# Two-layer graph network: summed edge messages, then relational attention, layer-normalised

A Trainium2 kernel in Tile, and a series of changes to it. Each change is traced through the code, then its result is given.

Edges are handled in 196 groups of up to two runs of 512, each run adding into a window of 96 destination nodes. Layer 0 (`sum0`, `finish0`) gathers source rows, forms messages on TensorE and adds them into `xa`; layer 1 (`sum1`, `finish1`, `scale1`) keeps a running maximum in `top` and weighted sums in `acc`. The functions are generators, and the calls `group`, `node` and `scaled` fix the order in which their steps are issued, so that several groups are in flight. 106 slots from group 90 on finish 125-node tiles whose sums are complete; `slot_row` names each slot's tile, computed from the lowest destinations of the later groups. Tile supplies the waits and gives slots in the pools, while `psc` holds one PSUM bank throughout.

## The inputs

The reference program's inputs, by name, type and shape:

~~~text
x: float32 [12500, 64]
src: int32 [200000]
dst: int32 [200000]
edge_attr_32: float32 [200000, 32]
edge_type_8: int32 [200000]
L0_gnn_u: float32 [16, 32]
L0_gnn_W1: float32 [192, 64]
L0_gnn_b1: float32 [64]
L0_gnn_W2: float32 [160, 64]
L0_gnn_b2: float32 [64]
L1_gnn_fc_weight: float32 [8, 64, 64]
L1_gnn_attn_weight: float32 [8, 128, 1]
~~~

## The kernel

This version passes the check below.

~~~python
from contextlib import ExitStack
import concourse.bass as bass
import concourse.tile as tile
from concourse import mybir
from concourse._compat import with_exitstack
from concourse.bass import ds
from concourse.ap import dram_disjoint_views
from concourse.masks import make_identity
F32 = mybir.dt.float32
BF16 = mybir.dt.bfloat16
I32 = mybir.dt.int32
AF = mybir.ActivationFunctionType
OP = mybir.AluOpType
AX = mybir.AxisListType
ENG = mybir.EngineType
PSUM = bass.MemoryType.PSUM
N, E, D, DE, NR = 12500, 200000, 64, 32, 8
P = 125
EC = 128
NT = N // P
KS = 4
RE = KS * EC
S = 2
K = S * KS
RQ = 4
NCE = -(-E // EC)
NRE = -(-NCE // KS)
NRUN = -(-NRE // RQ) * RQ
NC = NRUN * KS
NG = -(-NRE // S)
W = 96
NWIN = (N + W - 1) // W
GX = 5
FIRST = 90
NSL = NG - FIRST
LAST = 6
NPT, JT, JQ = 5, 20, 4
NP = 128 * JT
MID = 3
NTAB = NPT * NP
NQ1 = 4
Q = 3 * NR + 1
C = D + 1
EPS = 1e-5
@with_exitstack
def gnn_kernel(ctx: ExitStack, tc, x, xT, xP, src, dstp, dst, et, eaT, u, W1, b1, W2, b2, fc, aw, out):
    nc = tc.nc
    consts = ctx.enter_context(tc.tile_pool(name="consts", bufs=1))
    keep = ctx.enter_context(tc.tile_pool(name="keep", bufs=1))
    dram = ctx.enter_context(tc.tile_pool(name="dram", bufs=1, space=bass.MemoryType.DRAM))
    fixed = ctx.enter_context(tc.tile_pool(name="fixed", bufs=1, space=PSUM))
    a_tab = dram.tile([NTAB, D], F32, name="a_tab")
    b_tab = dram.tile([NTAB, D], F32, name="b_tab")
    z_tab = dram.tile([N * NR, D + 1], F32, name="z_tab")
    d_tab = dram.tile([N + W, Q], BF16, name="d_tab")
    x1_tab = dram.tile([N, D], F32, name="x1_tab")
    bases = dram.tile([3, NRUN], F32, name="bases")
    rel_tab = dram.tile([NRUN, RE], BF16, name="rel_tab")
    views = {"z": z_tab, "d": d_tab, "x1": x1_tab, "out": out}
    views = {name: [*dram_disjoint_views(t[:, :], LAST), t[:, :]] for name, t in views.items()}
    def place(name, i=None):
        return views[name][max(-1, i - NG + LAST) if i is not None else -1]
    def gather(to, table, idx, chunks):
        for k in range(chunks):
            nc.gpsimd.indirect_dma_start(
                out=to[:, k, :], out_offset=None, in_=table[:, :],
                in_offset=bass.IndirectOffsetOnAxis(ap=idx[:, k:k + 1], axis=0))
        if chunks < to.shape[1]:
            nc.gpsimd.memset(to[:, chunks:, :], 0.0)
    nodes = ctx.enter_context(ExitStack())
    npool = nodes.enter_context(tc.tile_pool(name="nodes", bufs=1))
    xa = npool.tile([2 * D, NTAB], F32, name="xa")
    bpool = nodes.enter_context(tc.tile_pool(name="sources", bufs=12))
    def rows_of(table, idx, n, chunks):
        bg = bpool.tile([EC, n * KS, D], F32, name="bg")
        gather(bg, table, idx, chunks)
        return bg
    with (
        tc.tile_pool(name="pre", bufs=1) as pre,
        tc.tile_pool(name="pre_ps", bufs=1, space=PSUM) as pps,
        tc.manual_schedule(),
    ):
        NQ = NRUN // RQ
        part = [slice(k * NP, (k + 1) * NP) for k in range(NPT)]
        half = [slice(k * NP // 2, (k + 1) * NP // 2) for k in range(NPT)]
        src_h = keep.tile([EC, GX * K], I32, name="src_h")
        nc.sync.dma_start(src_h, src[:, :GX * K])
        w1x = consts.tile([2 * D, 2, D], F32, name="w1x")
        for h in range(2):
            nc.scalar.dma_start(w1x[h * D:(h + 1) * D], W1[0:2 * D, :].rearrange("(s i) o -> i s o", s=2))
        u0 = consts.tile([DE, 1], F32, name="u0")
        nc.scalar.dma_start(u0, u[0:1, :].rearrange("o c -> c o"))
        w1u = consts.tile([DE, D], F32, name="w1u")
        nc.scalar.dma_start(w1u, W1[2 * D + DE:, :])
        c1 = consts.tile([128, D], F32, name="c1")
        nc.scalar.dma_start(c1, b1.partition_broadcast(128))
        dg = pre.tile([NQ, RQ, RE], I32, name="dg")
        nc.sync.dma_start(dg, dst.rearrange("(q r) e -> q r e", r=RQ))
        for k in range(NPT):
            (nc.scalar if k == 0 or k % 2 else nc.sync).dma_start(xa[:, half[k]], xP[:, half[k]])
        w2u = consts.tile([DE, D], F32, name="w2u")
        nc.sync.dma_start(w2u, W2[2 * D:, :])
        c2 = consts.tile([P, D], F32, name="c2")
        nc.sync.dma_start(c2, b2.partition_broadcast(P))
        w1e = consts.tile([128, D], F32, name="w1e")
        nc.sync.dma_start(w1e[W:, :], W1[2 * D:2 * D + DE, :])
        dst_i = keep.tile([EC, NC], I32, name="dst_i")
        nc.sync.dma_start(dst_i, dstp)
        src_i = keep.tile([EC, NC], I32, name="src_i")
        nc.sync.dma_start(src_i, src)
        ident = consts.tile([128, 128], F32, name="ident")
        make_identity(nc, ident)
        none = consts.tile([128, 1], F32, name="none")
        nc.vector.memset(none, 0.0)
        iota = consts.tile([128, 128], F32, name="iota")
        nc.gpsimd.iota(iota, pattern=[[1, 128]], base=0, channel_multiplier=0,
                       allow_small_or_imprecise_dtypes=True)
        iota_p = consts.tile([128, 1], F32, name="iota_p")
        nc.gpsimd.iota(iota_p, pattern=[[0, 1]], base=0, channel_multiplier=1,
                       allow_small_or_imprecise_dtypes=True)
        steps = consts.tile([128, NWIN], F32, name="steps")
        nc.gpsimd.iota(steps, pattern=[[W, NWIN]], base=0, channel_multiplier=0,
                       allow_small_or_imprecise_dtypes=True)
        firsts = consts.tile([P, NT], F32, name="firsts")
        nc.gpsimd.iota(firsts, pattern=[[P, NT]], base=0, channel_multiplier=0,
                       allow_small_or_imprecise_dtypes=True)
        paces = consts.tile([1, NSL], F32, name="paces")
        nc.gpsimd.iota(paces, pattern=[[P, NSL]], base=0, channel_multiplier=0,
                       allow_small_or_imprecise_dtypes=True)
        own_rows = [rows_of(x, src_h[:, g * K:(g + 1) * K], S, K) for g in range(GX)]
        eps = consts.tile([P, 1], F32, name="eps")
        nc.vector.memset(eps, EPS)
        one_f = consts.tile([1, 1], F32, name="one_f")
        nc.vector.memset(one_f, 1.0)
        ones_row = consts.tile([1, W], BF16, name="ones_row")
        nc.vector.memset(ones_row, 1.0)
        dqs = []
        for j in range(2):
            t = keep.tile([P, Q], BF16, name=f"dq{j}")
            nc.vector.memset(t[:, 3 * NR:], 1.0)
            dqs.append(t)
        zero_q = pre.tile([W, Q], BF16, name="zero_q")
        nc.vector.memset(zero_q, 0.0)
        lo = [pre.tile([1, 2 * NG], F32, name=f"lo{i}") for i in range(2)]
        for t in lo:
            nc.vector.memset(t, float(N))
        up = [pre.tile([1, 2 * NSL], F32, name=f"up{i}") for i in range(2)]
        for t in up:
            nc.vector.memset(t, float(P))
        nc.sync.dma_start(d_tab[N:, :], zero_q)
        minus_p = consts.tile([128, 1], F32, name="minus_p")
        nc.vector.tensor_scalar_mul(minus_p, iota_p, -1.0)
        psc = fixed.tile([128, 512], F32, name="psc")
        nc.vector.tensor_copy(psc[:, :W], iota[:, :W])
        iota_n, iota_r = psc[:EC, :W], psc[:EC, :NR]
        def common(c, wu):
            n = c.shape[0]
            ps = pps.tile([128, D], F32, name="ps_c", tag="ps_ab0", bufs=3)
            nc.tensor.matmul(ps[:n], u0.to_broadcast([DE, n]), wu, start=True, stop=True)
            nc.vector.tensor_add(c, c, ps[:n])
        low = pre.tile([NQ, RQ], F32, name="low")
        nc.vector.tensor_reduce(low, dg, AX.X, OP.min)
        nc.sync.dma_start(bases[0].rearrange("(q r) -> q r", r=RQ), low)
        base_b = keep.tile([EC, NRUN], F32, name="base_b")
        nc.sync.dma_start(base_b, bases[0].partition_broadcast(EC))
        dr = pre.tile([NQ, RQ, RE], BF16, name="dr")
        nc.vector.tensor_sub(dr, dg, low.unsqueeze(2).to_broadcast([NQ, RQ, RE]))
        nc.sync.dma_start(rel_tab.rearrange("(q r) e -> q r e", r=RQ), dr)
        high = pre.tile([NQ, RQ], F32, name="high")
        nc.vector.tensor_reduce(high, dg, AX.X, OP.max)
        nc.vector.tensor_sub(high, high, low)
        past = pre.tile([NQ, RQ, NWIN], F32, name="past")
        nc.vector.tensor_tensor(past, steps[:NQ, None, :].to_broadcast([NQ, RQ, NWIN]),
                                high.unsqueeze(2).to_broadcast([NQ, RQ, NWIN]), OP.is_le)
        count = pre.tile([NQ, RQ], F32, name="count")
        nc.vector.tensor_reduce(count, past, AX.X, OP.add)
        nc.sync.dma_start(bases[1].rearrange("(q r) -> q r", r=RQ), count)
        begun = pre.tile([NQ, RQ, NT], F32, name="begun")
        nc.vector.tensor_tensor(begun, firsts[:NQ, None, :].to_broadcast([NQ, RQ, NT]),
                                low.unsqueeze(2).to_broadcast([NQ, RQ, NT]), OP.is_le)
        at = pre.tile([NQ, RQ], F32, name="at")
        nc.vector.tensor_reduce(at, begun, AX.X, OP.add)
        nc.vector.tensor_scalar(at, at, -1.0, float(P), OP.add, OP.mult)
        nc.sync.dma_start(bases[2].rearrange("(q r) -> q r", r=RQ), at)
        both = pre.tile([1, 3, NRUN], F32, name="both")
        nc.sync.dma_start(both, bases.rearrange("(o s) r -> o s r", o=1))
        common(c1, w1u)
        def tables(k):
            b_k = pre.tile([128, JT, D], F32, name="b_s", bufs=3)
            a_k = pre.tile([128, JT, D], F32, name="a_s", bufs=3)
            for i in range(0, JT // 2, JQ):
                n = min(JQ, JT // 2 - i)
                ps = [pps.tile([128, JQ, 2, D], F32, name=f"ps_ab{h}", bufs=3) for h in range(2)]
                for j in range(n):
                    at = k * NP // 2 + (i + j) * 128
                    for h in range(2):
                        rows = slice(h * D, (h + 1) * D)
                        nc.tensor.matmul(ps[h][:, j, :, :], xa[rows, at:at + 128], w1x[rows, :, :], start=True, stop=True)
                for h in range(2):
                    mine = slice(2 * i + h, 2 * (i + n), 2)
                    nc.scalar.copy(b_k[:, mine, :], ps[h][:, :n, 1, :])
                    nc.vector.tensor_add(a_k[:, mine, :], ps[h][:, :n, 0, :], c1[:, None, :].to_broadcast([128, n, D]))
            nc.scalar.dma_start(b_tab[part[k], :].rearrange("(p j) d -> p j d", j=JT), b_k)
            nc.sync.dma_start(a_tab[part[k], :].rearrange("(p j) d -> p j d", j=JT), a_k)
            nc.scalar.copy(xa[D:, half[k]], none[D:].to_broadcast([D, NP // 2]))
            nc.scalar.copy(xa[D:, half[NPT - 1].stop:][:, half[k]], none[D:].to_broadcast([D, NP // 2]))
        for k in range(MID):
            tables(k)
        aws = []
        for j in range(4):
            t = npool.tile([128, S, D], F32, name=f"aw{j}")
            nc.scalar.copy(t[W:, :, :], w1e[W:, None, :].to_broadcast([DE, S, D]))
            aws.append(t)
        et_i = keep.tile([EC, NC], I32, name="et_i")
        w2x = consts.tile([2 * D, D], F32, name="w2x")
        fcw = consts.tile([2 * D, NR, D], F32, name="fcw")
        wsd = consts.tile([D, 2, NR], F32, name="wsd")
        awb = consts.tile([D, 2, NR, D], F32, name="awb")
        loads = [(et_i, et), (w2x, W2[0:2 * D, :]), *((fcw[h * D:(h + 1) * D], fc.rearrange("r i o -> i r o")) for h in range(2))]
        loads += [(awb[:, s, :, :], aw[:, s * D:(s + 1) * D].partition_broadcast(D)) for s in range(2)]
        loads += [(xa[:D, p:p + 2500], xT[:, p:p + 2500]) for p in range(0, N, 2500)]
        rel = keep.tile([EC, NC], F32, name="rel")
        nc.vector.tensor_sub(
            rel.rearrange("p (r k) -> p r k", k=KS), dst_i.rearrange("p (r k) -> p r k", k=KS),
            base_b.unsqueeze(2).to_broadcast([EC, NRUN, KS]))
        row_i = keep.tile([EC, NC], I32, name="row_i")
        def later():
            nc.vector.scalar_tensor_tensor(row_i, src_i, float(NR), et_i, OP.mult, OP.add)
            for s in range(2):
                nc.vector.tensor_mul(awb[:, s, :, :], awb[:, s, :, :], fcw[:D])
                nc.vector.tensor_reduce(wsd[:, s, :], awb[:, s, :, :], AX.X, OP.add)
        base_row = keep.tile([1, NRUN], I32, name="base_row")
        count_row = keep.tile([1, NRUN], I32, name="count_row")
        rest = keep.tile([1, 1], I32, name="rest")
        slot_row = keep.tile([1, NSL], I32, name="slot_row")
        nc.vector.tensor_copy(base_row, both[:, 0, :])
        nc.vector.tensor_copy(count_row, both[:, 1, :])
        more = pre.tile([1, 1], F32, name="more")
        nc.vector.tensor_reduce(more, both[:, 1, :], AX.X, OP.max)
        one = pre.tile([1, 1], F32, name="one")
        nc.vector.tensor_scalar(one, more, 1.5, None, OP.is_lt)
        nc.vector.tensor_reduce(lo[0][:, :NG - 1], both[:, 2, S:].rearrange("o (g s) -> o g s", s=S), AX.X, OP.min)
        step = 1
        while step < NG:
            nc.vector.tensor_tensor(lo[1][:, :NG], lo[0][:, :NG], lo[0][:, step:step + NG], OP.min)
            lo.reverse()
            step *= 2
        nc.vector.scalar_tensor_tensor(up[0][:, NSL:], lo[0][:, FIRST:NG], one, paces, OP.mult, OP.subtract)
        step = 1
        while step < NSL:
            nc.vector.tensor_tensor(up[1][:, NSL:], up[0][:, NSL:], up[0][:, NSL - step:2 * NSL - step], OP.min)
            up.reverse()
            step *= 2
        done = pre.tile([1, NSL], F32, name="done")
        nc.vector.scalar_tensor_tensor(done, up[0][:, NSL:], float(P), paces, OP.min, OP.add)
        nc.vector.tensor_scalar(rest, done[:, NSL - 1:], float(N), None, OP.is_lt)
        nc.vector.tensor_scalar(slot_row, done, -float(P), 0.0, OP.add, OP.max)
        for k in range(MID, NPT):
            tables(k)
        common(c2, w2u)
    def window_of(row, at, *engines):
        return nc.values_load(row[0:1, at], engines=engines, min_val=0, max_val=N - 1,
                              skip_runtime_bounds_check_because="a destination, so a node")
    def values(row, engine, most):
        return list(nc.values_load_multi_w_load_instructions(
            row, engines=[engine], min_val=0, max_val=most,
            skip_runtime_bounds_check_because="each is of a node")[1])
    def any_left():
        return nc.values_load(rest[0:1, 0:1], min_val=0, max_val=1)
    def anew(edges, node):
        with tc.For_i(0, NRUN) as r:
            n = nc.values_load(count_row[0:1, ds(r, 1)], min_val=1, max_val=NWIN)
            with tc.For_i(0, n) as w:
                edges(r, w)
        with tc.For_i(0, N, P) as n0:
            node(nc.s_assert_within(n0, 0, N - P, skip_runtime_bounds_check_because="the first node of a tile"))
    def spread(psum, row, n):
        if row.shape[0] == W:
            return row
        ps = psum.tile([W, n, 512], F32, name="ps_row")
        for s in range(n):
            nc.tensor.matmul(ps[:, s, :RE], ones_row, row[:, s, :], start=True, stop=True)
        return ps[:, :, :RE]
    def choose(work, rel_of, n, bufs=2):
        oh = work.tile([EC, n * KS, W], F32, name="oh", bufs=bufs)
        nc.vector.tensor_tensor(oh, iota_n[:, None, :].to_broadcast([EC, n * KS, W]),
                                rel_of.unsqueeze(2).to_broadcast([EC, n * KS, W]), OP.is_equal)
        return oh
    def further(work, r, w):
        chunks = ds(r * KS, KS)
        idx = work.tile([EC, KS], I32, name="x_idx")
        nc.vector.tensor_copy(idx, src_i[:, chunks])
        rl = work.tile([EC, KS], F32, name="x_rel")
        nc.vector.tensor_scalar(rl, dst_i[:, chunks], base_b[:, ds(r, 1)], None, OP.subtract)
        nc.vector.tensor_scalar(rl, rl, steps[:, ds(w, 1)], None, OP.subtract)
        row_i = work.tile([1, RE], I32, name="x_row_i")
        nc.sync.dma_start(row_i, dst[ds(r, 1), :])
        nc.vector.tensor_scalar(row_i, row_i, base_b[0:1, ds(r, 1)], None, OP.subtract)
        row = work.tile([1, 1, RE], BF16, name="x_row")
        nc.vector.tensor_scalar(row[:, 0, :], row_i, steps[0:1, ds(w, 1)], None, OP.subtract)
        base = nc.s_assert_within(
            window_of(base_row, ds(r, 1), ENG.DVE, ENG.SP, ENG.Activation) + w * W, 0, N - 1,
            skip_runtime_bounds_check_because="the window holds a destination of the run")
        return idx, rl, row, base
    def sum0(work, psum, n, raw, bg_of, rel_of, row_of, ea_of, wins_of, aw_t, xa=xa):
        row = row_of()
        cb = work.tile([128, n, RE], F32, name="cb", bufs=4)
        nc.sync.dma_start(cb[W:, :, :], ea_of.rearrange("r c e -> c r e"))
        for s, b in enumerate(wins_of(ENG.SP)):
            nc.sync.dma_start(aw_t[:W, s, :], a_tab[ds(b, W), :])
        bg = bg_of()
        yield
        ps_row = spread(psum, row, n)
        if raw:
            bT = work.tile([D, n, RE], F32, name="bT", bufs=3)
            turned = psum.tile([D, n, KS, EC], F32, name="turned")
            for s in range(n):
                for i in range(KS):
                    nc.tensor.transpose(turned[:, s, i, :], bg[:, s * KS + i, :], ident)
                nc.scalar.copy(bT[:, s, :], turned[:, s, :, :].rearrange("d i e -> d (i e)"))
        yield
        nc.vector.tensor_scalar(cb[:W, :, :], ps_row, iota_p[:W], None, OP.is_equal)
        yield
        pm = psum.tile([EC, n * KS, D], F32, name="pm")
        for k in range(n * KS):
            s, i = divmod(k, KS)
            nc.tensor.matmul(pm[:, k, :], cb[:, s, i * EC:(i + 1) * EC], aw_t[:, s, :], start=True, stop=not raw)
            if raw:
                nc.tensor.matmul(pm[:, k, :], bT[:, s, i * EC:(i + 1) * EC], w1x[:D, 1, :], start=False, stop=True)
        oh = choose(work, rel_of, n)
        yield
        msg = work.tile([EC, n * KS, D], F32, name="msg")
        if raw:
            nc.scalar.activation(msg, pm, AF.Relu)
        else:
            nc.vector.tensor_add(msg, pm, bg)
            nc.scalar.activation(msg, msg, AF.Relu)
        yield
        pa = psum.tile([128, n, W], F32, name="pa")
        for k in range(n * KS):
            s, i = divmod(k, KS)
            nc.tensor.matmul(pa[D:, s, :], msg[:, k, :], oh[:, k, :], start=(i == 0), stop=(i == KS - 1))
        yield
        wins = wins_of(ENG.DVE)
        yield
        for s, b in enumerate(wins):
            mine = xa[D:, ds(b, W)]
            nc.vector.tensor_add(mine, mine, pa[D:, s, :])
    def parts(work, v, to, shape):
        rest = work.tile(shape, F32, name="rest")
        nc.vector.tensor_copy(to(0), v)
        nc.vector.tensor_sub(rest, v, to(0))
        nc.vector.tensor_copy(to(1), rest)
        nc.vector.tensor_sub(to(2), rest, to(1))
    def finish0(work, psum, n0_of, dq, xa=xa, i=None, bank="pz"):
        at = n0_of(ENG.SP)
        xn = work.tile([P, D], F32, name="xn", bufs=6)
        nc.sync.dma_start(xn, x[ds(at, P), :])
        yield
        n0 = n0_of(ENG.DVE)
        yield
        xs = work.tile([2 * D, P], F32, name="xs")
        nc.vector.tensor_copy(xs, xa[:, ds(n0, P)])
        yield
        po = psum.tile([P, D], F32, name="po")
        nc.tensor.matmul(po, xs, w2x, start=True, stop=True)
        yield
        y = work.tile([P, D], F32, name="y")
        nc.vector.tensor_add(y, po, c2)
        nc.vector.scalar_tensor_tensor(y, y, 0.0, xn, OP.max, OP.add)
        st = work.tile([P, nc.vector.BN_STATS_DIM], F32, name="ln_st")
        nc.vector.bn_stats(out=st, in_=y)
        mv = work.tile([P, nc.vector.BN_AGGR_DIM], F32, name="ln_mv")
        nc.vector.bn_aggr(out=mv, in_=st)
        v = work.tile([P, 1], F32, name="ln_v1")
        nc.scalar.activation(v, mv[:, 1:2], AF.Sqrt, bias=eps)
        yield
        nc.vector.reciprocal(v, v)
        x1 = work.tile([P, 2, D], F32, name="x1")
        nc.vector.tensor_scalar(x1, y[:, None, :].to_broadcast([P, 2, D]), mv[:, 0:1], v, OP.subtract, OP.mult)
        nc.sync.dma_start(place("x1", i)[ds(at, P), :], x1[:, 0, :])
        yield
        pz = psum.tile([128, 2, 512], F32, name=bank)
        px = pz[:, 1, 256:256 + P]
        nc.tensor.transpose(px, x1.rearrange("p h d -> p (h d)"), ident[:P, :P])
        yield
        x1T = work.tile([2 * D, P], F32, name="x1T")
        nc.vector.tensor_copy(x1T, px)
        yield
        for h in range(2):
            rows = slice(h * D, (h + 1) * D)
            nc.tensor.matmul(pz[:P, h, :256], x1T[rows], fcw[rows, h * NR // 2:(h + 1) * NR // 2, :], start=True, stop=True)
        yield
        pw = psum.tile([P, D], F32, name="pw")
        nc.tensor.matmul(pw[:, :2 * NR], x1T[:D], wsd.rearrange("d s r -> d (s r)"), start=True, stop=True)
        yield
        z = work.tile([P, NR, D + 1], F32, name="z", bufs=3)
        nc.scalar.copy(z[:, :, :D].rearrange("p (h r) d -> p h r d", h=2),
                       pz[:P, :, :256].rearrange("p h (r d) -> p h r d", d=D))
        nc.vector.tensor_copy(z[:, :, D], pw[:, :NR])
        nc.sync.dma_start(
            place("z", i)[ds(at * NR, P * NR), :].rearrange("(p r) c -> p (r c)", r=NR),
            z.rearrange("p r c -> p (r c)"))
        parts(work, pw[:, NR:2 * NR], lambda i: dq[:, i * NR:(i + 1) * NR], [P, NR])
        nc.sync.dma_start(place("d", i)[ds(at, P), :], dq)
    def slot(i):
        return lambda engine: nc.values_load(
            slot_row[0:1, i - FIRST:i - FIRST + 1], engines=[engine], min_val=0, max_val=N - P,
            skip_runtime_bounds_check_because="the first node of a tile")
    def span(g):
        n = min(S, NRE - g * S)
        return n, min(n * KS, NCE - g * K), slice(g * K, g * K + n * KS)
    def row_load(work, g):
        def load():
            n = span(g)[0]
            row = work.tile([W, n, RE], BF16, name="row", bufs=4)
            nc.sync.dma_start(row.rearrange("p s e -> p (s e)"),
                              rel_tab[g * S:g * S + n, :].rearrange("s e -> (s e)").partition_broadcast(W))
            return row
        return load
    def wins_load(g):
        return lambda engine: values(base_row[0:1, g * S:g * S + span(g)[0]], engine, N - 1)
    def all_of(pieces):
        for _ in pieces:
            pass
    class Banks:
        def __init__(self, pool, tags={}, **bufs):
            self.pool, self.tags, self.bufs = pool, tags, bufs
        def tile(self, shape, dt, name):
            return self.pool.tile(shape, dt, name=name, tag=self.tags.get(name, name), bufs=self.bufs.get(name, 1))
    groups, slots = {}, {}
    def group(g):
        if 0 <= g < NG:
            next(groups[g], None)
    def node(i):
        if i in slots:
            next(slots[i], None)
    def in_order(pieces):
        for piece in pieces.split():
            {"g": group, "n": node, "s": scaled}[piece[0]](NG + int(piece[1:]))
    def scaled(i):
        next(scales[i], None)
    with (
        tc.tile_pool(name="l0", bufs=2) as work,
        tc.tile_pool(name="l0_ps", bufs=1, space=PSUM) as pool,
        tc.manual_schedule(),
    ):
        psum = Banks(pool, {"po": "small", "pw": "small", "turned": "pz"})
        for i in range(-3, NG - 2):
            g = i + 3
            if g < NG:
                n, chunks, c = span(g)
                bg_of = (lambda g=g: own_rows[g]) if g < GX else (
                    lambda c=c, n=n, chunks=chunks: rows_of(b_tab, src_i[:, c], n, chunks))
                groups[g] = sum0(work, psum, n, g < GX, bg_of, rel[:, c], row_load(work, g),
                                 eaT[g * S:g * S + n], wins_load(g), aws[g % 4])
            if FIRST <= g < NG:
                slots[g] = finish0(work, psum, slot(g), dqs[g % 2], i=g, bank="ps_row" if g == NG - 1 else "pz")
            group(i + 3)
            if i >= 2 and loads:
                nc.scalar.dma_start(*loads.pop(0))
            if i == 20:
                later()
            node(i + 3)
            node(i - 2)
            group(i)
            node(i - 1)
            node(i - 2)
            group(i)
            group(i + 2)
            group(i)
            node(i)
            node(i - 1)
            node(i - 2)
            node(i - 1)
            group(i)
            node(i)
            node(i - 1)
            group(i + 3)
            group(i + 1)
            node(i)
        in_order("""
            n-4 n-3 n-3 g-2 g-1 g-2 g-2 n-4 g-1 g-2 n-1 n-2 n-2 n-4 g-1 g-1 g-1 n-2 n-1 n-3
            n-2 n-3 n-1 n-3 n-1 n-3 n-2 n-1 n-3 n-2 n-2 n-1 n-1 n-2 n-2 n-2 n-1 n-1 n-1""")
    nodes.close()
    def sums_of(pool):
        acc = pool.tile([C, N + W], F32, name="acc")
        top = pool.tile([C, N + W], F32, name="top")
        for t in (acc, top):
            nc.scalar.copy(t, none[:C].to_broadcast([C, N + W]))
        return acc, top
    sums = ctx.enter_context(ExitStack())
    acc, top = sums_of(sums.enter_context(tc.tile_pool(name="late", bufs=1)))
    def sum1(work, psum, n, chunks, idx, rel_of, et_of, row_of, wins_of, odd=0):
        row = row_of()
        dw = work.tile([W, n, Q], BF16, name="dw", bufs=4)
        for s, b in enumerate(wins_of(ENG.SP)):
            nc.sync.dma_start(dw[:, s, :], d_tab[ds(b, W), :])
        zg = work.tile([EC, n * KS, C], F32, name="zg", bufs=5)
        gather(zg, z_tab, idx, chunks)
        yield
        off = work.tile([W, n, RE], BF16, name="off")
        nc.scalar.activation(off, spread(psum, row, n), AF.Abs, bias=minus_p[:W])
        yield
        yield
        ohT = work.tile([W, n, RE], BF16, name="ohT", bufs=4)
        nc.scalar.activation(ohT, off, AF.Relu, bias=1.0, scale=-1.0)
        yield
        pq = psum.tile([EC, n * KS, Q], F32, name="pq")
        for k in range(n * KS):
            s, i = divmod(k, KS)
            nc.tensor.matmul(pq[:, k, :], ohT[:, s, i * EC:(i + 1) * EC], dw[:, s, :], start=True, stop=True)
        yield
        oh = choose(work, rel_of, n, bufs=3)
        yield
        er = work.tile([EC, n * KS, NR], F32, name="er")
        nc.vector.tensor_tensor(er, iota_r[:, None, :].to_broadcast([EC, n * KS, NR]),
                                et_of.unsqueeze(2).to_broadcast([EC, n * KS, NR]), OP.is_equal)
        ed = work.tile([EC, n * KS, 3, NR], F32, name="ed")
        nc.vector.tensor_tensor(ed, pq[:, :, :3 * NR].rearrange("p k (j r) -> p k j r", j=3),
                                er.unsqueeze(2).to_broadcast([EC, n * KS, 3, NR]), OP.mult)
        e = work.tile([EC, n * KS], F32, name="e")
        nc.vector.tensor_reduce(e, ed.rearrange("p k j r -> p k (j r)"), AX.X, OP.add)
        yield
        nc.vector.tensor_add(e, e, zg[:, :, D])
        score = psc[:EC, W + odd * K:W + odd * K + n * KS]
        nc.vector.scalar_tensor_tensor(score, e, 0.0, pq[:, :, 3 * NR], OP.max, OP.mult)
        half = KS // 2
        by_run, es = oh.rearrange("p (s i) w -> p s i w", s=n), score.rearrange("p (s i) -> p s i", s=n)
        oe = work.tile([EC, n, half, W], F32, name="oe")
        other = psc[:EC, 128:128 + n * half * W].rearrange("p (s i w) -> p s i w", s=n, i=half)
        for to, i in ((oe, slice(0, half)), (other, slice(half, KS))):
            nc.vector.tensor_mul(to, by_run[:, :, i, :], es[:, :, i].unsqueeze(3).to_broadcast([EC, n, half, W]))
        t = work.tile([EC, n, W], F32, name="t")
        nc.vector.tensor_max(other[:, :, 1, :], oe[:, :, 1, :], other[:, :, 1, :])
        nc.vector.tensor_max(t, oe[:, :, 0, :], other[:, :, 0, :])
        nc.vector.tensor_max(t, t, other[:, :, 1, :])
        yield
        pt = psum.tile([128, n * (EC + W)], F32, name="pt")
        tt = pt[:W, :n * EC].rearrange("p (s e) -> p s e", s=n)
        rows = pt[:C, n * EC:].rearrange("p (s w) -> p s w", s=n)
        for s in range(n):
            nc.tensor.transpose(tt[:, s, :], t[:, s, :], ident[:EC, :EC])
        yield
        wins, wins_a = wins_of(ENG.DVE), wins_of(ENG.Activation)
        yield
        m = work.tile([W, n], F32, name="m")
        nc.vector.tensor_reduce(m, tt, AX.X, OP.max)
        for s in range(n):
            nc.tensor.matmul(rows[:, s, :], m[:, s:s + 1].to_broadcast([W, C]), ident[:W, :W],
                             start=True, stop=True)
        yield
        most = work.tile([C, n, W], F32, name="most")
        d = work.tile([C, n, W], F32, name="d")
        for s in range(S):
            if s < n:
                nc.vector.tensor_max(most[:, s, :], top[:, ds(wins[s], W)], rows[:, s, :])
                nc.vector.tensor_sub(d[:, s, :], top[:, ds(wins[s], W)], most[:, s, :])
                nc.scalar.copy(top[:, ds(wins_a[s], W)], most[:, s, :])
            yield
        pb = psum.tile([128, 2 * n * W + n + 3 * n * KS], F32, name="pb")
        factor, sums = (pb[:C, j * n * W:(j + 1) * n * W].rearrange("c (s w) -> c s w", s=n) for j in range(2))
        column = pb[:W, 2 * n * W:2 * n * W + n]
        pm = pb[:, 2 * n * W + n:].rearrange("p (k j) -> p k j", j=3)
        for s in range(n):
            nc.tensor.matmul(column[:, s:s + 1], most[0:1, s, :], one_f, start=True, stop=True)
        yield
        mq = work.tile([W, n, 3], BF16, name="mq")
        parts(work, column, lambda i: mq[:, :, i], [W, n])
        yield
        for k in range(n * KS):
            s, i = divmod(k, KS)
            nc.tensor.matmul(pm[:, k, :], ohT[:, s, i * EC:(i + 1) * EC], mq[:, s, :], start=True, stop=True)
        yield
        em = work.tile([EC, n * KS], F32, name="em")
        nc.vector.tensor_reduce(em, pm, AX.X, OP.add)
        nc.vector.tensor_sub(em, score, em)
        nc.scalar.activation(factor, d, AF.Exp)
        wz = work.tile([EC, n * KS, C], F32, name="wz")
        nc.scalar.activation(wz[:, :, D], em, AF.Exp)
        for k in range(n * KS):
            nc.scalar.activation(wz[:, k, :D], zg[:, k, :D], AF.Copy, scale=wz[:, k, D:])
        yield
        for k in range(n * KS):
            s, i = divmod(k, KS)
            nc.tensor.matmul(sums[:, s, :], wz[:, k, :], oh[:, k, :], start=(i == 0), stop=(i == KS - 1))
        yield
        for s, b in enumerate(wins):
            mine = acc[:, ds(b, W)]
            nc.vector.tensor_mul(mine, mine, factor[:, s, :])
            nc.vector.tensor_add(mine, mine, sums[:, s, :])
    def finish1(work, psum, n0_of, y_of, tell=lambda n0: None):
        n0 = n0_of(ENG.SP)
        xn = work.tile([P, D], F32, name="xn1", bufs=5)
        nc.sync.dma_start(xn, x1_tab[ds(n0, P), :])
        tell(n0)
        yield
        n0 = n0_of(ENG.Activation)
        own = work.tile([C, P], F32, name="own")
        nc.scalar.copy(own, acc[:, ds(n0, P)])
        yield
        pl = psum.tile([P, C], F32, name="pl")
        nc.tensor.transpose(pl, own, ident[:C, :C])
        yield
        y, mv = y_of()
        den = work.tile([P, 1], F32, name="den")
        nc.vector.tensor_scalar_max(den, pl[:, D:], 1e-30)
        nc.vector.reciprocal(den, den)
        nc.vector.scalar_tensor_tensor(y, pl[:, :D], den, xn, OP.mult, OP.add)
        st = work.tile([P, nc.vector.BN_STATS_DIM], F32, name="ln_st")
        nc.vector.bn_stats(out=st, in_=y)
        nc.vector.bn_aggr(out=mv, in_=st)
    def scale1(work, n0s, y, mv, js=(None,), last=False):
        n = len(n0s)
        v = work.tile([P, n], F32, name="ln_v")
        nc.scalar.activation(v, mv[:, :n, 1], AF.Sqrt, bias=eps)
        if not last:
            back = work.tile([1, 1], F32, name="back")
            nc.scalar.activation(back, none[:1], AF.Exp)
        yield
        nc.vector.reciprocal(v, v)
        shift = work.tile([P, n], F32, name="ln_shift")
        nc.vector.scalar_tensor_tensor(shift, mv[:, :n, 0], -1.0, v, OP.mult, OP.mult)
        yield
        for j, (n0, i) in enumerate(zip(n0s, js)):
            nc.scalar.activation(y[:, j, :], y[:, j, :], AF.Identity, bias=shift[:, j:j + 1], scale=v[:, j:j + 1])
            nc.sync.dma_start(place("out", i)[ds(n0, P), :], y[:, j, :])
    with (
        tc.tile_pool(name="l1", bufs=2) as work,
        tc.tile_pool(name="l1_ps", bufs=1, space=PSUM) as pool,
        tc.manual_schedule(),
    ):
        psum = Banks(pool, pq=2, pb=2)
        groups, slots, ys, scales, places = {}, {}, {}, {}, {}
        def y_of(i):
            q, at = divmod(i - FIRST, NQ1)
            if at == 0:
                ys[q] = (work.tile([P, NQ1, D], F32, name="y1"),
                         work.tile([P, NQ1, nc.vector.BN_AGGR_DIM], F32, name="ln_mv"))
            return ys[q][0][:, at, :], ys[q][1][:, at, :]
        for i in range(-3, NG - 2):
            g = i + 3
            if g < NG:
                n, chunks, c = span(g)
                groups[g] = sum1(work, psum, n, chunks, row_i[:, c], rel[:, c], et_i[:, c],
                                 row_load(work, g), wins_load(g), g % 2)
            if i >= FIRST:
                slots[i] = finish1(work, psum, slot(i), lambda i=i: y_of(i), lambda n0, i=i: places.update({i: n0}))
            group(i + 3)
            node(i)
            group(i)
            group(i - 1)
            group(i + 2)
            group(i + 1)
            group(i + 2)
            node(i - 3)
            group(i)
            group(i)
            group(i + 2)
            group(i - 1)
            group(i - 1)
            group(i + 1)
            group(i)
            group(i)
            group(i - 1)
            group(i - 2)
            group(i - 1)
            group(i)
            node(i - 3)
            for q in scales:
                next(scales[q], None)
            group(i)
            node(i - 2)
            for q in scales:
                next(scales[q], None)
            q, at = divmod(i - 3 - FIRST, NQ1)
            if i - 3 >= FIRST and at == NQ1 - 1:
                js = range(i - 3 - at, i - 2)
                scales = {q: scale1(work, [places[j] for j in js], *ys[q], js)}
                next(scales[q])
        some = any_left()
        for i in (NG - 2, NG - 1):
            slots[i] = finish1(work, psum, slot(i), lambda i=i: y_of(i), lambda n0, i=i: places.update({i: n0}))
        q = (NSL - 1) // NQ1
        first = FIRST + q * NQ1
        def batch(q, js):
            yield from scale1(work, [places[j] for j in js], *ys[q], js, last=True)
        scales = {NG: batch(q - 1, range(first - NQ1, first)), NG + 1: batch(q, range(first, NG))}
        in_order("""
            g-3 g-2 g-3 g-2 g-1 g-3 g-3 g-1 g-2 g-2 g-2 g-4 g-2 g-1 n-2 g-2 g-3 g-1 g-2 g-2 n-5 g-1 g-2 g-1
            g-1 n-4 n-5 g-2 n-4 g-1 g-3 n-4 g-1 g-1 n-3 g-1 g-2 g-1 g-2 n-2 g-1 n-3 n-3 n-1 s0 n-2 n-2 g-1
            g-1 n-1 n-1 s0 s0 n-1 s1 s1 s1""")
    sums.close()
    with tc.For_i(0, some):
        with (
            tc.tile_pool(name="r0", bufs=1) as work,
            tc.tile_pool(name="r0_ps", bufs=1, space=PSUM) as psum,
        ):
            xr = work.tile([2 * D, N + W], F32, name="xr")
            nc.sync.dma_start(xr[:D, :N], xT)
            nc.scalar.copy(xr[D:, :], none[D:].to_broadcast([D, N + W]))
            awr = work.tile([128, 1, D], F32, name="awr")
            nc.scalar.copy(awr[W:, 0, :], w1e[W:, :])
            def edges0(r, w):
                idx, rl, row, base = further(work, r, w)
                bg = work.tile([EC, KS, D], F32, name="bg")
                def bg_of():
                    gather(bg, b_tab, idx, KS)
                    return bg
                all_of(sum0(work, psum, 1, False, bg_of, rl, lambda: row, eaT[ds(r, 1)], lambda engine: [base],
                            awr, xr))
            anew(edges0, lambda at: all_of(finish0(work, psum, lambda engine: at, dqs[0], xr)))
        with (
            tc.tile_pool(name="r1", bufs=1) as work,
            tc.tile_pool(name="r1_ps", bufs=1, space=PSUM) as psum,
        ):
            acc, top = sums_of(work)
            def edges1(r, w):
                idx, rl, row, base = further(work, r, w)
                chunks = ds(r * KS, KS)
                etx = work.tile([EC, KS], I32, name="x_et")
                nc.vector.tensor_copy(etx, et_i[:, chunks])
                nc.vector.tensor_copy(idx, row_i[:, chunks])
                all_of(sum1(work, psum, 1, KS, idx, rl, etx, lambda: row, lambda engine: [base]))
            def node1(at):
                y = work.tile([P, 1, D], F32, name="y1")
                mv = work.tile([P, 1, nc.vector.BN_AGGR_DIM], F32, name="ln_mv")
                all_of(finish1(work, psum, lambda engine: at, lambda: (y[:, 0, :], mv[:, 0, :])))
                all_of(scale1(work, [at], y, mv))
            anew(edges1, node1)
def kernel(x, src, dst, edge_attr_32, edge_type_8, L0_gnn_u, L0_gnn_W1, L0_gnn_b1, L0_gnn_W2,
           L0_gnn_b2, L1_gnn_fc_weight, L1_gnn_attn_weight):
    import numpy as np
    import concourse.bacc as bacc
    from concourse.bass_utils import run_bass_kernel_spmd
    x, src, dst, ea, et = (np.asarray(a) for a in (x, src, dst, edge_attr_32, edge_type_8))
    more = NC * EC - E
    srcp, etp, dstp, dstr = (np.pad(a, (0, more), mode="edge") for a in (src, et, dst, dst))
    dstp[E:] = 1 << 20
    by_chunk = [a.reshape(NC, EC).T for a in (srcp, dstp, etp)]
    eap = np.pad(ea, ((0, more), (0, 0)))
    given = {
        "x": x,
        "xT": x.T,
        "xP": np.pad(x, ((0, NTAB - N), (0, 0))).reshape(NPT, 128, JT // 2, 2, D).transpose(3, 4, 0, 2, 1).reshape(
            2 * D, NTAB // 2),
        "src": by_chunk[0],
        "dstp": by_chunk[1],
        "dst": dstr.reshape(NRUN, RE),
        "et": by_chunk[2],
        "eaT": eap.reshape(NRUN, RE, DE).transpose(0, 2, 1),
        "u": L0_gnn_u,
        "W1": L0_gnn_W1,
        "b1": L0_gnn_b1,
        "W2": L0_gnn_W2,
        "b2": L0_gnn_b2,
        "fc": L1_gnn_fc_weight,
        "aw": np.asarray(L1_gnn_attn_weight)[:, :, 0],
    }
    nc = bacc.Bacc("TRN2", target_bir_lowering=False, num_devices=1)
    arrays, args = {}, []
    for name, a in given.items():
        a = np.ascontiguousarray(a)
        arrays[f"in_{name}"] = a
        args.append(nc.dram_tensor(f"in_{name}", a.shape, mybir.dt.from_np(a.dtype), kind="ExternalInput").ap())
    args.append(nc.dram_tensor("out", (N, D), F32, kind="ExternalOutput").ap())
    with tile.TileContext(nc) as tc:
        gnn_kernel(tc, *args)
    r = run_bass_kernel_spmd(nc, [arrays], core_ids=[0])
    return r.results[0]["out"]
~~~

## The check

Each version is built for the chip and then run in the instruction-level simulator with its race detector on. The run must end, and the outputs must be finite and agree with the reference within bounds. A version can fail by a data race (a PSUM bank conflict among them), a semaphore race, a deadlock, NaN or inf, wrong values, a read of memory that it has not written, or a refusal by the build. The simulator fills memory that was never written with NaN and refuses most reads of bytes that still belong to an earlier tile. Tile gives a tile its slot at its first write; tiles of one tag take their slots in the order in which the code first writes them, while other ready work may be reordered; a deadlock over slots is found when the kernel is built.

## Change 1, to the kernel above

~~~diff
--- before.py
+++ after.py
@@ -630,7 +630,7 @@
         tc.tile_pool(name="l1_ps", bufs=1, space=PSUM) as pool,
         tc.manual_schedule(),
     ):
-        psum = Banks(pool, pq=2, pb=2)
+        psum = Banks(pool, pq=2, pb=3)
         groups, slots, ys, scales, places = {}, {}, {}, {}, {}
         def y_of(i):
             q, at = divmod(i - FIRST, NQ1)
@@ -647,13 +647,13 @@
             if i >= FIRST:
                 slots[i] = finish1(work, psum, slot(i), lambda i=i: y_of(i), lambda n0, i=i: places.update({i: n0}))
             group(i + 3)
-            node(i)
+            node(i - 1)
             group(i)
             group(i - 1)
             group(i + 2)
             group(i + 1)
             group(i + 2)
-            node(i - 3)
+            node(i - 4)
             group(i)
             group(i)
             group(i + 2)
@@ -663,21 +663,23 @@
             group(i)
             group(i)
             group(i - 1)
+            group(i - 3)
             group(i - 2)
-            group(i - 1)
+            group(i)
+            node(i - 4)
+            for q in scales:
+                next(scales[q], None)
             group(i)
             node(i - 3)
             for q in scales:
                 next(scales[q], None)
-            group(i)
-            node(i - 2)
-            for q in scales:
-                next(scales[q], None)
-            q, at = divmod(i - 3 - FIRST, NQ1)
-            if i - 3 >= FIRST and at == NQ1 - 1:
-                js = range(i - 3 - at, i - 2)
+            q, at = divmod(i - 4 - FIRST, NQ1)
+            if i - 4 >= FIRST and at == NQ1 - 1:
+                js = range(i - 4 - at, i - 3)
                 scales = {q: scale1(work, [places[j] for j in js], *ys[q], js)}
                 next(scales[q])
+        for q in scales:
+            all_of(scales[q])
         some = any_left()
         for i in (NG - 2, NG - 1):
             slots[i] = finish1(work, psum, slot(i), lambda i=i: y_of(i), lambda n0, i=i: places.update({i: n0}))
@@ -687,7 +689,7 @@
             yield from scale1(work, [places[j] for j in js], *ys[q], js, last=True)
         scales = {NG: batch(q - 1, range(first - NQ1, first)), NG + 1: batch(q, range(first, NG))}
         in_order("""
-            g-3 g-2 g-3 g-2 g-1 g-3 g-3 g-1 g-2 g-2 g-2 g-4 g-2 g-1 n-2 g-2 g-3 g-1 g-2 g-2 n-5 g-1 g-2 g-1
+            n-3 n-6 g-5 g-4 n-6 n-5 g-3 g-2 g-3 g-2 g-1 g-3 g-3 g-1 g-2 g-2 g-2 g-4 g-2 g-1 n-2 g-2 g-3 g-1 g-2 g-2 n-5 g-1 g-2 g-1
             g-1 n-4 n-5 g-2 n-4 g-1 g-3 n-4 g-1 g-1 n-3 g-1 g-2 g-1 g-2 n-2 g-1 n-3 n-3 n-1 s0 n-2 n-2 g-1
             g-1 n-1 n-1 s0 s0 n-1 s1 s1 s1""")
     sums.close()
~~~

The change gives `pb` a third buffer, runs the last two steps of `sum1` and the steps of `finish1` an iteration later, and rewrites the tail to match. Two things are to be checked: whether `finish1` copies `own` from `acc` only after the additions its slot needs, and whether the three slots of `oh` cover every group between `choose` and its `sums` matmul.

The calls give each group 19 steps: `group(i + 3)` 1, `group(i + 2)` 3, `group(i + 1)` 2, `group(i)` 7, `group(i - 1)` 4, `group(i - 2)` 1, `group(i - 3)` 1. Group j's step 19, the addition to `acc`, comes at i = j+3, above the `node(i - 3)` that copies `own`; in the tail `g-5` precedes `n-5`. The first place holds.

`oh` is written in step 6, the second `group(i + 1)`, and last read by the `sums` matmul of step 18, now `group(i - 2)`. At i = 2 groups 0, 1 and 2 hold all three slots when group 3 asks. `tc.manual_schedule()` keeps each engine in written order. VectorE stops at group 3's `oh`, with group 2's `m` (step 11) behind it. TensorE needs that `m` for group 2's `rows` matmul, and group 0's `sums` matmul, which would release a slot, is written after it.

VectorE waits for TensorE and TensorE for VectorE. The loads of `zg` and `dw` run ahead until their five and four slots are full, and nothing moves again.

Verdict: it deadlocks.

Result: the version deadlocked.

~~~text
DeadlockException: Deadlock detected!
Tile dw_18991 (needed by I-18997, InstDMACopy from kernel.py::498) is waiting for a slot of tag 'dw' (without tag= or offset=, a tile's tag is its name) of pool 'l1' (bufs=4); all of that tag's slots are held by dw_18475, dw_18596, dw_18725, dw_18858.
Tile zg_18733 (needed by I-18736, InstDMACopy from kernel.py::65) is waiting for a slot of tag 'zg' (without tag= or offset=, a tile's tag is its name) of pool 'l1' (bufs=5); all of that tag's slots are held by zg_18304, zg_18343, zg_18393, zg_18483, zg_18604.
Tile oh_18677 (needed by I-18678, InstTensorTensor from kernel.py::286) is waiting for a slot of tag 'oh' (without tag= or offset=, a tile's tag is its name) of pool 'l1' (bufs=3); all of that tag's slots are held by oh_18381, oh_18449, oh_18556.
[cut]
~~~

## Change 2, to the kernel above

~~~diff
--- before.py
+++ after.py
@@ -413,9 +413,8 @@
     def row_load(work, g):
         def load():
             n = span(g)[0]
-            row = work.tile([W, n, RE], BF16, name="row", bufs=4)
-            nc.sync.dma_start(row.rearrange("p s e -> p (s e)"),
-                              rel_tab[g * S:g * S + n, :].rearrange("s e -> (s e)").partition_broadcast(W))
+            row = work.tile([1, n, RE], BF16, name="row", bufs=4)
+            nc.sync.dma_start(row, rel_tab[g * S:g * S + n, :].rearrange("(o s) e -> o s e", o=1))
             return row
         return load
     def wins_load(g):
~~~

The change loads `row` onto one partition instead of `W`, so that `spread` builds the copies by matmul into `ps_row` in both layers. Two things are to be checked: whether the tiles of `l1_ps`, `ps_row` included, fit in the PSUM banks beside `psc`, and whether each `ps_row` in `l0_ps` is read by `cb` before the next group or the last `finish0` writes that slot.

`psc` is [128, 512] F32 in `fixed`, which stays open: one of eight banks, so seven are left. `row.shape[0]` is now 1, so `spread` skips its early return and tiles `ps_row` as [W, n, 512] F32. With n = 2 that is 4096 bytes a partition, two banks. `sum1` calls `spread` as well, through the `Banks` over `l1_ps`. That pool then holds `pq` twice (200 F32 each, one bank), `pt` once (448 F32), `pb` twice (410 F32 each), `pl` once (65 F32) and `ps_row` at two banks: 2 + 1 + 2 + 1 + 2 = 8 banks, 16 KiB a partition.

In `l0_ps`, `pz` 2, `ps_row` 2, `pm`, `pa` and `small` make seven. Group g writes `ps_row` at the second `group(i + 3)` of i = g-3; `cb` reads it at `group(i + 2)` of i = g-2, before group g+1 writes. Slot NG-1 takes that bank only in `in_order`, after the last read. Layer 0 is in order, but `l1_ps` asks for eight banks where seven exist, so it cannot be placed.

Verdict: the build refuses it.

Result: the version was refused by the build.

~~~text
ValueError: Not enough space for pool "l1_ps" with 16 kb per partition, max_allocated=0 in MemoryType.PSUM. There was 7 banks left
  Pool allocated at kernel.py:629
  line 767, in kernel: gnn_kernel(tc, *args)
~~~

## Change 3, to the kernel above

~~~diff
--- before.py
+++ after.py
@@ -275,8 +275,6 @@
         with tc.For_i(0, N, P) as n0:
             node(nc.s_assert_within(n0, 0, N - P, skip_runtime_bounds_check_because="the first node of a tile"))
     def spread(psum, row, n):
-        if row.shape[0] == W:
-            return row
         ps = psum.tile([W, n, 512], F32, name="ps_row")
         for s in range(n):
             nc.tensor.matmul(ps[:, s, :RE], ones_row, row[:, s, :], start=True, stop=True)
@@ -547,8 +545,7 @@
         m = work.tile([W, n], F32, name="m")
         nc.vector.tensor_reduce(m, tt, AX.X, OP.max)
         for s in range(n):
-            nc.tensor.matmul(rows[:, s, :], m[:, s:s + 1].to_broadcast([W, C]), ident[:W, :W],
-                             start=True, stop=True)
+            nc.tensor.transpose(rows[:, s, :], m[:, s:s + 1].to_broadcast([W, C]), ident[:W, :W])
         yield
         most = work.tile([C, n, W], F32, name="most")
         d = work.tile([C, n, W], F32, name="d")
~~~

The change removes the early return from `spread`, so that every `row` goes through the matmul with `ones_row`, and fills `rows` by transpose instead of matmul. Two things are to be checked: whether `ones_row` and the `row` that `row_load` supplies span the same partitions in the matmul of `spread`, and whether the transpose of the broadcast `m` leaves the same values in `rows`.

`ones_row` is tiled [1, W], so as stationary operand it contracts over one partition. `row_load` is untouched and tiles `row` as [W, n, RE], so `row[:, s, :]` spans 96 partitions. In the version it starts from, `if row.shape[0] == W:` kept such a tile away from the matmul. Now group 0 reaches `nc.tensor.matmul(ps[:, s, :RE], ones_row, row[:, s, :], start=True, stop=True)` in the second step of `sum0`, at the second `group(i + 3)` of i = -3. One side contracts over 1, the other over 96, so the instruction cannot be formed.

The broadcast `m` is [96, 65] and `ident[:W, :W]` is 96 by 96, both F32. Matmul and transpose both form the transposed operand times the identity, so `rows` would hold the same maxima on 65 partitions.

A second fault lies in `sum1`, whose `spread` would add a two-bank `ps_row` to `l1_ps`: with `pq` 2, `pt` 1, `pb` 2 and `pl` 1, eight banks against the seven beside `psc`. The `l0` block is traced earlier, so the build stops at the mismatched contraction in `sum0`.

Verdict: the build refuses it.

Result: the version was refused by the build.

~~~text
AssertionError: matmul contraction dimension (K) mismatch: lhsT has 1, rhs has 96
  line 477, in gnn_kernel: group(i + 3)
  line 432, in group: next(groups[g], None)
  line 311, in sum0: ps_row = spread(psum, row, n)
  line 280, in spread: nc.tensor.matmul(ps[:, s, :RE], ones_row, row[:, s, :], start=True, stop=True)
~~~

## Change 4, to the kernel above

~~~diff
--- before.py
+++ after.py
@@ -511,7 +511,7 @@
             s, i = divmod(k, KS)
             nc.tensor.matmul(pq[:, k, :], ohT[:, s, i * EC:(i + 1) * EC], dw[:, s, :], start=True, stop=True)
         yield
-        oh = choose(work, rel_of, n, bufs=3)
+        oh = choose(work, rel_of, n, bufs=4)
         yield
         er = work.tile([EC, n * KS, NR], F32, name="er")
         nc.vector.tensor_tensor(er, iota_r[:, None, :].to_broadcast([EC, n * KS, NR]),
@@ -630,7 +630,7 @@
         tc.tile_pool(name="l1_ps", bufs=1, space=PSUM) as pool,
         tc.manual_schedule(),
     ):
-        psum = Banks(pool, pq=2, pb=2)
+        psum = Banks(pool, pq=2, pb=3)
         groups, slots, ys, scales, places = {}, {}, {}, {}, {}
         def y_of(i):
             q, at = divmod(i - FIRST, NQ1)
@@ -647,13 +647,13 @@
             if i >= FIRST:
                 slots[i] = finish1(work, psum, slot(i), lambda i=i: y_of(i), lambda n0, i=i: places.update({i: n0}))
             group(i + 3)
-            node(i)
+            node(i - 1)
             group(i)
             group(i - 1)
             group(i + 2)
             group(i + 1)
             group(i + 2)
-            node(i - 3)
+            node(i - 4)
             group(i)
             group(i)
             group(i + 2)
@@ -663,8 +663,12 @@
             group(i)
             group(i)
             group(i - 1)
+            group(i - 3)
             group(i - 2)
-            group(i - 1)
+            group(i)
+            node(i - 4)
+            for q in scales:
+                next(scales[q], None)
             group(i)
             node(i - 3)
             for q in scales:
@@ -687,7 +691,7 @@
             yield from scale1(work, [places[j] for j in js], *ys[q], js, last=True)
         scales = {NG: batch(q - 1, range(first - NQ1, first)), NG + 1: batch(q, range(first, NG))}
         in_order("""
-            g-3 g-2 g-3 g-2 g-1 g-3 g-3 g-1 g-2 g-2 g-2 g-4 g-2 g-1 n-2 g-2 g-3 g-1 g-2 g-2 n-5 g-1 g-2 g-1
+            n-3 n-6 g-5 g-4 n-6 n-5 g-3 g-2 g-3 g-2 g-1 g-3 g-3 g-1 g-2 g-2 g-2 g-4 g-2 g-1 n-2 g-2 g-3 g-1 g-2 g-2 n-5 g-1 g-2 g-1
             g-1 n-4 n-5 g-2 n-4 g-1 g-3 n-4 g-1 g-1 n-3 g-1 g-2 g-1 g-2 n-2 g-1 n-3 n-3 n-1 s0 n-2 n-2 g-1
             g-1 n-1 n-1 s0 s0 n-1 s1 s1 s1""")
     sums.close()
~~~

The change adds a buffer each to `oh` and `pb`, gives each group one more `group(i)` call, runs the first and fourth steps of `finish1` an iteration later, and keeps the condition that starts `scale1`. Two things are to be checked: whether `finish1` has written all four columns of `y` and `mv` when `scale1` reads them, and whether the slots of `oh` and `pb` cover every group still using them.

The kept condition takes `divmod(i - 3 - FIRST, NQ1)`, so `js` is i-6 to i-3, and `next(scales[q])` issues `nc.scalar.activation(v, mv[:, :n, 1], AF.Sqrt, bias=eps)` with n = 4 at the bottom of iteration i. A column of `mv` is written by `nc.vector.bn_aggr(out=mv, in_=st)`, in the fourth step of `finish1`. Slot j now takes step 1 at `node(i - 1)` of i = j+1, step 2 at the kept `node(i - 2)` of i = j+2, step 3 at `node(i - 3)` of i = j+3, and step 4 at the first `node(i - 4)` of i = j+4.

The condition first holds at i = 96. Slots 90, 91 and 92 have filled columns 0 to 2 of `ln_mv`; slot 93 has got no further than the transpose into `pl`, and writes column 3 at i = 97. The square root reads that column unwritten. A chip would take leftover bytes for slot 93's variance.

The slots are enough: with eight `group(i)` calls, step 14 falls at i = g, step 18 at i = g+1 and step 19 at i = g+2. When group i+1 asks for `oh`, groups i and i-1 hold two of four, and `pb`, written at the last `group(i)` of i = g and released at i = g+2, serves two groups with three. The read of `ln_mv` alone ends the run.

Verdict: it reads memory that it has not written, or goes out of bounds.

Result: the version read memory that it had not written, or went out of bounds.

~~~text
RuntimeError: Attempt to read data for sbuf tensor ln_mv_30932 (id: 3838) accessed memory that's partially uninitialized
~~~

## Change 5, to the kernel above

~~~diff
--- before.py
+++ after.py
@@ -275,8 +275,6 @@
         with tc.For_i(0, N, P) as n0:
             node(nc.s_assert_within(n0, 0, N - P, skip_runtime_bounds_check_because="the first node of a tile"))
     def spread(psum, row, n):
-        if row.shape[0] == W:
-            return row
         ps = psum.tile([W, n, 512], F32, name="ps_row")
         for s in range(n):
             nc.tensor.matmul(ps[:, s, :RE], ones_row, row[:, s, :], start=True, stop=True)
@@ -413,9 +411,8 @@
     def row_load(work, g):
         def load():
             n = span(g)[0]
-            row = work.tile([W, n, RE], BF16, name="row", bufs=4)
-            nc.sync.dma_start(row.rearrange("p s e -> p (s e)"),
-                              rel_tab[g * S:g * S + n, :].rearrange("s e -> (s e)").partition_broadcast(W))
+            row = work.tile([1, n, RE], BF16, name="row", bufs=4)
+            nc.sync.dma_start(row, rel_tab[g * S:g * S + n, :].rearrange("(o s) e -> o s e", o=1))
             return row
         return load
     def wins_load(g):
~~~

The change loads `row` onto one partition and makes `spread` always copy it to `W` partitions by matmul into `ps_row`, without its early return. Two things are to be checked: whether `ps_row` in `l0_ps` is read by `cb` before its slot is written again, and whether `l1_ps`, with `ps_row` now allocated there by `sum1`, fits in the PSUM banks that `psc` leaves.

In `sum0`, `spread` tiles `ps_row` as [W, 2, 512] F32, two banks, and writes it from `ones_row` and `row`, each on one partition. Group g writes at the second `group(i + 3)` of i = g-3. `cb` reads at `group(i + 2)` of i = g-2, and group g+1 writes only at the second `group(i + 3)` below it. `pz` 2, `ps_row` 2, `pm` 1, `pa` 1 and `small` 1 make seven banks, so layer 0 holds.

`psc` occupies one of eight banks for the whole kernel, which leaves seven. `sum1` passes `spread(psum, row, n)` to its `AF.Abs` activation, and the same two-bank `ps_row` now enters `l1_ps`. The other tags there are `pq` with two buffers of 200 F32, `pt` with one of 448, `pb` with two of 410, and `pl` with one of 65; each buffer is padded to a bank of 512 F32. The sum is 2 + 1 + 2 + 1 = 6, plus 2 for `ps_row`: 8 banks, or 16 KiB a partition. Seven banks cannot hold `l1_ps`, and the kernel cannot be built.

Verdict: the build refuses it.

Result: the version was refused by the build.

~~~text
ValueError: Not enough space for pool "l1_ps" with 16 kb per partition, max_allocated=0 in MemoryType.PSUM. There was 7 banks left
  Pool allocated at kernel.py:627
  line 765, in kernel: gnn_kernel(tc, *args)
~~~
